# A change to a kernel

A Trainium2 kernel in Tile for eight cores. Each change is traced through the code before it is run; then its result is given, and at the end why.

## The inputs

From the reference program:

~~~python
kernel_name = 'mk_prb_d1_jaxref_r8_314585'
~~~

The reference program's inputs, by name, type and shape, before any split over the cores:

~~~text
L0_attn_x: bfloat16 [4, 1024, 256]
L0_attn_W_kvd: bfloat16 [256, 64]
L0_attn_b_kvd: bfloat16 [64]
L0_attn_W_ku: bfloat16 [64, 2048]
L0_attn_b_ku: bfloat16 [2048]
L0_attn_W_vu: bfloat16 [64, 2048]
L0_attn_b_vu: bfloat16 [2048]
L0_attn_W_kr: bfloat16 [64, 1024]
L0_attn_b_kr: bfloat16 [1024]
L0_attn_W_qd: bfloat16 [256, 192]
L0_attn_b_qd: bfloat16 [192]
L0_attn_W_qu: bfloat16 [192, 2048]
L0_attn_b_qu: bfloat16 [2048]
L0_attn_W_qr: bfloat16 [192, 1024]
L0_attn_b_qr: bfloat16 [1024]
L0_attn_W_o: bfloat16 [2048, 256]
L0_attn_b_o: bfloat16 [256]
L0_ffn_weight: bfloat16 [256, 256]
L0_ffn_bias: bfloat16 [256]
~~~

## The kernel

This version passes the check below.

~~~python
import numpy as np
import concourse.bass as bass
import concourse.tile as tile
from concourse import mybir
F32 = mybir.dt.float32
F16 = mybir.dt.float16
BF = mybir.dt.bfloat16
I32 = mybir.dt.int32
ACT = mybir.ActivationFunctionType
ALU = mybir.AluOpType
AX = mybir.AxisListType
PSUM = bass.MemoryType.PSUM
ALL = [list(range(8))]
def input_shard_spec():
    hb = "hbm"
    return {
        "L0_attn_x": (("core_a", "core_b"), None, None),
        "L0_attn_W_ku": (None, hb),
        "L0_attn_b_ku": (hb,),
        "L0_attn_W_vu": (None, hb),
        "L0_attn_b_vu": (hb,),
        "L0_attn_W_kr": (None, hb),
        "L0_attn_b_kr": (hb,),
        "L0_attn_W_qu": (None, hb),
        "L0_attn_b_qu": (hb,),
        "L0_attn_W_qr": (None, hb),
        "L0_attn_b_qr": (hb,),
        "L0_attn_W_o": (hb, None),
    }
def _tables():
    inv = 1.0 / 10000.0 ** (np.arange(0, 64, 2) / 64.0)
    ang = inv[:, None] * np.arange(1024)[None, :]
    c, s = np.cos(ang), np.sin(ang)
    cos = np.concatenate([c, c, c, c], 0).astype(np.float16)
    sin = np.concatenate([-s, s, -s, s], 0).astype(np.float16)
    return np.stack([cos, sin], 1)
def kernel(tc, ins, outs):
    nc = tc.nc
    g = lambda n: ins["L0_attn_" + n]
    out = outs[0]
    sc = float(1.0 / np.sqrt(192.0))
    ET = mybir.EngineType
    tabs_d = nc.inline_tensor(_tables(), name="ropetab")
    perm_d = nc.inline_tensor(np.eye(128, dtype=np.float16)[np.arange(128) ^ 32], name="perm")
    with (
        tc.tile_pool(name="cst", bufs=1) as cst,
        tc.tile_pool(name="wrk", bufs=2) as wrk,
        tc.tile_pool(name="pp", bufs=3) as pp,
        tc.tile_pool(name="psS", bufs=1, space=PSUM) as psS,
    ):
        S_, A_, V_, G_, T_ = nc.sync, nc.scalar, nc.vector, nc.gpsimd, nc.tensor
        PS = psS.tile([128, 8, 512], F32, name="PS")
        SS = [PS[:, 2 * j:2 * j + 2, :].rearrange("p b k -> p (b k)") for j in range(2)]
        cz = PS[:, 7, :]
        ring = [0]
        def mb():
            ring[0] ^= 1
            return PS[:, 4 + ring[0], :]
        def v3(ap, k, dt=F32):
            return ap.bitcast(dt).rearrange("p (b k) -> p b k", k=k)
        def c4(n=4):
            return v3(cz[:, 0:65 * n], 65)
        xr = g("x")[0].rearrange("(t p) c -> p t c", p=128)
        xt = [cst.tile([128, 4, 256], BF, name=f"xt{h}") for h in range(2)]
        permt = cst.tile([128, 128], F16, name="permt")
        idt = cst.tile([128, 128], F16, name="idt")
        wcat = cst.tile([128, 2, 256], BF, name="wcat")
        wkv = cst.tile([128, 1024], BF, name="wkv")
        wqua = cst.tile([128, 1024], BF, name="wqua")
        wqub = cst.tile([64, 1024], BF, name="wqub")
        browa = cst.tile([10, 128], BF, name="browa")
        browb = cst.tile([16, 128], BF, name="browb")
        wq1 = cst.tile([128, 512], BF, name="wq1")
        wq2 = cst.tile([128, 512], BF, name="wq2")
        wkr = cst.tile([128, 512], BF, name="wkr")
        tabs = cst.tile([128, 2, 1024], F16, name="tabs")
        wo = cst.tile([128, 8, 256], BF, name="wo")
        wf = cst.tile([128, 2, 256], BF, name="wf")
        bo = cst.tile([128, 2, 256], BF, name="bo")
        row = lambda ap, p=128: ap.rearrange("(t p) -> t p", p=p)
        S_.dma_start(xt[0][:, 0:2, :], xr[:, 0:2, :])
        A_.dma_start(xt[0][:, 2:4, :], xr[:, 2:4, :])
        A_.dma_start(permt[:], perm_d[:, :])
        A_.preload_act_table(ACT.Sqrt)
        S_.dma_start(wqua[:], g("W_qu")[0:128, :])
        S_.dma_start(wkv[0:64, :], g("W_ku")[:, :])
        S_.dma_start(wkv[64:128, :], g("W_vu")[:, :])
        S_.dma_start(wcat[:, :, 0:192], g("W_qd").rearrange("(k p) c -> p k c", p=128))
        S_.dma_start(wcat[:, :, 192:256], g("W_kvd").rearrange("(k p) c -> p k c", p=128))
        S_.dma_start(wqub[:], g("W_qu")[128:192, :])
        V_.memset(idt[:].bitcast(F32), 0.0)
        warm = cst.tile([128, 512], F16, name="warm")
        V_.memset(warm[:].bitcast(F32), 0.0)
        for _ in range(8):
            T_.matmul(PS[:, 6, :], warm[:, 0:128], warm[:], start=True, stop=True)
        G_.affine_select(idt[:], idt[:], pattern=[[-1, 128]], compare_op=ALU.not_equal, fill=1.0, base=0,
                         channel_multiplier=1)
        G_.dma_start(browa[0:1, :], row(g("b_qd")[0:128]))
        G_.dma_start(browa[1:2, 0:64], row(g("b_qd")[128:192], 64))
        G_.dma_start(browa[1:2, 64:128], row(g("b_kvd"), 64))
        G_.dma_start(browa[6:10, :], row(g("b_kr")))
        G_.dma_start(browa[2:6, :], row(g("b_qr")))
        G_.dma_start(browb[0:8, :], row(g("b_qu")))
        G_.dma_start(browb[8:16, :], row(g("b_vu")))
        S_.dma_start(xt[1][:], xr[:, 4:8, :])
        S_.dma_start(wkr[64:128, :], g("W_kr")[:, :])
        S_.dma_start(wq1[:], g("W_qr")[0:128, :])
        S_.dma_start(wq2[0:64, :], g("W_qr")[128:192, :])
        S_.dma_start(tabs[:, :, 0:512], tabs_d[:, :, 0:512])
        S_.dma_start(tabs[:, :, 512:1024], tabs_d[:, :, 512:1024])
        id16, perm = idt[:], permt[:]
        idb = cst.tile([128, 128], BF, name="idb")
        cmask = cst.tile([128, 128], BF, name="cmask")
        mhalf = cst.tile([128, 4], F32, name="mhalf")
        a1 = cst.tile([128, 4, 2, 64], F16, name="a1")
        a2 = cst.tile([128, 4, 2, 64], F16, name="a2")
        xnT = [cst.tile([128, 2, 512], F16, name=f"xnT{h}") for h in range(2)]
        m0 = [cst.tile([128, 512], F16, name=f"m0_{h}") for h in range(2)]
        m1 = [cst.tile([128, 512], F16, name=f"m1_{h}") for h in range(2)]
        KQ = [cst.tile([128, 8, 2, 512], F16, name=f"KQ{h}") for h in range(2)]
        Vt = [cst.tile([128, 4, 65], F16, name=f"Vt{h}") for h in range(2)]
        bT = cst.tile([128, 10], F32, name="bT")
        bTh = cst.tile([128, 16], BF, name="bTh")
        bqr = cst.tile([128, 4], F32, name="bqr")
        wkvT = cst.tile([128, 8, 128], BF, name="wkvT")
        wquTa = cst.tile([128, 8, 128], BF, name="wquTa")
        wquTb = cst.tile([128, 8, 64], BF, name="wquTb")
        lb = cst.tile([128, 4], F32, name="lb")
        Mt = cst.tile([128, 4, 256], F16, name="Mt")
        bwT = cst.tile([128, 2, 256], F16, name="bwT")
        bsum = cst.tile([128, 256], F32, name="bsum")
        bias2 = cst.tile([128, 256], F32, name="bias2")
        xb = [cst.tile([128, 4, 256], F32, name=f"xb{h}") for h in range(2)]
        a1v = a1[:].rearrange("p t e k -> p t (e k)")
        a2v = a2[:].rearrange("p t e k -> p t (e k)")
        eps = cst.tile([128, 1], F32, name="eps")
        V_.memset(eps[:], 1e-5)
        V_.memset(mhalf[:], -0.5)
        V_.memset(wq2[64:128, :].bitcast(F32), 0.0)
        V_.memset(wkr[0:64, :].bitcast(F32), 0.0)
        V_.memset(a2[64:128].rearrange("p a b c -> p (a b c)").bitcast(F32), 0.0)
        V_.memset(cmask[:], 0.0)
        for h in range(2):
            V_.memset(Vt[h][:, :, 64:65], 1.0)
        class LN:
            def __init__(s, h):
                s.h = h
            def stats(s, lo, hi):
                if lo == 0:
                    s.st = wrk.tile([128, 4, 6], F32, name="st")
                for t in range(lo, hi):
                    V_.bn_stats(s.st[:, t, :], xt[s.h][:, t, :])
            def rstd(s):
                s.mv = wrk.tile([128, 4, 2], F32, name="mv")
                for t in range(4):
                    V_.bn_aggr(s.mv[:, t, :], s.st[:, t, :])
                ve = wrk.tile([128, 4], F32, name="ve")
                s.rs = wrk.tile([128, 4], F32, name="rs")
                if s.h == 0:
                    A_.activation(ve[:], s.mv[:, :, 1], ACT.Sqrt, bias=eps[:])
                    V_.reciprocal(s.rs[:], ve[:])
                    A_.preload_act_table(ACT.Exp)
                    return
                V_.tensor_scalar_add(ve[:], s.mv[:, :, 1], 1e-5)
                G_.tensor_tensor(s.rs[:], ve[:], mhalf[:], op=ALU.pow)
            def scale(s, eng, lo=0, hi=4):
                if lo == 0:
                    s.xn = wrk.tile([128, 4, 256], F16, name="xn")
                for t in range(lo, hi):
                    eng.tensor_scalar(s.xn[:, t, :], xt[s.h][:, t, :], s.mv[:, t, 0:1], s.rs[:, t:t + 1],
                                     op0=ALU.subtract, op1=ALU.mult)
            def tr(s):
                px = v3(mb(), 512, F16)
                for t in range(4):
                    for k in range(2):
                        T_.transpose(px[:, k, t * 128:(t + 1) * 128], s.xn[:, t, k * 128:(k + 1) * 128], id16)
                V_.tensor_copy(xnT[s.h][:], px)
        def proj(h, m):
            pq = mb()
            for k in range(2):
                T_.matmul(pq, wcat[:, k, m * 128:(m + 1) * 128], xnT[h][:, k, :], start=(k == 0), stop=(k == 1))
            if m == 1:
                if h == 0:
                    V_.tensor_scalar_add(m1[h][:], pq, bT[:, 1:2])
                else:
                    A_.activation(m1[h][:], pq, ACT.Identity, bias=bT[:, 1:2])
                KTv = KQ[h][:, :, 0, :].rearrange("p (t e) s -> p t e s", e=2)
                src = m1[h][64:128, :].unsqueeze(1).broadcast_to([64, 4, 512])
                S_.dma_start(KTv[64:128, :, 0, :], src)
                S_.dma_start(KTv[0:64, :, 1, :], src)
            else:
                A_.activation(m0[h][:], pq, ACT.Identity, bias=bT[:, 0:1])
        def vals(h, b):
            pv = v3(b[:, 0:256], 128, F16)
            for b in range(4):
                T_.transpose(pv[:, b, :], m1[h][:, b * 128:(b + 1) * 128], id16)
            V_.tensor_copy(Vt[h][:, :, 0:64], pv[:, :, 64:128])
        class Prep:
            def __init__(s, h, t):
                s.h, s.t = h, t
                s.cs = slice(t * 128, (t + 1) * 128)
                tb = tabs[:, :, h * 512:(h + 1) * 512].unsqueeze(2).broadcast_to([128, 2, 2, 512])
                s.cos, s.sin = tb[:, 0], tb[:, 1]
            def key(s):
                s.r = wrk.tile([128, 2, 512], F16, name="raw", bufs=4)
                p = mb()
                T_.matmul(p, wkr[:, s.cs], m1[s.h][:], start=True, stop=True)
                A_.activation(s.r[:, 0, :], p, ACT.Identity, bias=bT[:, 6 + s.t:7 + s.t])
            def qry(s, first=False, p=None, swap=True):
                p = mb() if p is None else p
                T_.matmul(p, wq1[:, s.cs], m0[s.h][:], start=True, stop=False)
                T_.matmul(p, wq2[:, s.cs], m1[s.h][:], start=False, stop=True)
                if first:
                    V_.tensor_scalar(s.r[:, 1, :], p, sc, bqr[:, s.t:s.t + 1], op0=ALU.mult, op1=ALU.add)
                else:
                    A_.activation(s.r[:, 1, :], p, ACT.Identity, bias=bqr[:, s.t:s.t + 1], scale=sc)
                s.w = wrk.tile([128, 2, 512], F16, name="sw", bufs=4)
                s.rc = wrk.tile([128, 2, 512], F16, name="rc", bufs=4)
                if not first:
                    G_.tensor_mul(s.rc[:], s.r[:], s.cos)
                if swap and not first:
                    for a, b in ((0, 32), (32, 0), (64, 96), (96, 64)):
                        S_.dma_start(s.w[a:a + 32], s.r[b:b + 32])
            def lat(s, direct, pl=None):
                pl = mb() if pl is None else pl
                T_.matmul(pl, a1v[:, s.t], m0[s.h][:], start=True, stop=False)
                T_.matmul(pl, a2v[:, s.t], m1[s.h][:], start=False, stop=True)
                o, e = KQ[s.h][0:64, 2 * s.t + 1, 1, :], KQ[s.h][64:128, 2 * s.t, 1, :]
                if direct:
                    A_.activation(e, pl[64:128], ACT.Identity, bias=lb[64:128, s.t:s.t + 1], scale=sc)
                    A_.activation(o, pl[0:64], ACT.Identity, bias=lb[0:64, s.t:s.t + 1], scale=sc)
                else:
                    tmp = wrk.tile([128, 512], F16, name="lat")
                    A_.activation(tmp[:], pl, ACT.Identity, bias=lb[:, s.t:s.t + 1], scale=sc)
                    S_.dma_start(o, tmp[0:64])
                    S_.dma_start(e, tmp[64:128])
            def fast(s):
                pw = SS[1].rearrange("p (j k) -> p j k", j=2)
                for j in range(2):
                    T_.matmul(pw[:, j, :], perm, s.r[:, j, :], start=True, stop=True)
                V_.tensor_mul(s.rc[:], s.r[:], s.cos)
                V_.tensor_scalar_mul(lb[:], cz[:, 16:20], sc)
                V_.tensor_mul(s.w[:], pw, s.sin)
            def swap(s, banks):
                for j, p in enumerate(banks):
                    T_.matmul(p, perm, s.r[:, j, :], start=True, stop=True)
                    V_.tensor_mul(s.w[:, j, :], p, s.sin[:, j, :])
            def rope(s, direct, eng, swe=None):
                (swe or eng).tensor_mul(s.w[:], s.w[:], s.sin)
                s.add(direct, eng)
            def add(s, direct, eng):
                e, o = KQ[s.h][0:64, 2 * s.t, :, :], KQ[s.h][64:128, 2 * s.t + 1, :, :]
                if direct:
                    V_.tensor_add(e, s.rc[0:64], s.w[0:64])
                    eng.tensor_add(o, s.rc[64:128], s.w[64:128])
                else:
                    ra = wrk.tile([128, 2, 512], F16, name="ra")
                    eng.tensor_add(ra[:], s.rc[:], s.w[:])
                    S_.dma_start(e, ra[0:64])
                    S_.dma_start(o, ra[64:128])
        def outw(j):
            pm = v3(mb(), 256)
            for h in range(4 * j, 4 * j + 4):
                t, e = h // 2 - 2 * j, h % 2
                T_.matmul(pm[e * 64:(e + 1) * 64, t, :], wkvT[:, h, 64:128], wo[:, h, :], start=True, stop=True)
            A_.copy(Mt[:, 2 * j:2 * j + 2, :], pm)
        def outb():
            pb = mb()[:, 0:256]
            for h in range(8):
                T_.matmul(pb, bTh[:, 8 + h:9 + h].broadcast_to([128, 128]), wo[:, h, :],
                          start=(h == 0), stop=(h == 7))
            V_.scalar_tensor_tensor(bias2[:], pb, 2.0, bsum[:], op0=ALU.mult, op1=ALU.add)
        def resid(h):
            G_.tensor_add(xb[h][:], xt[h][:], bias2[:].unsqueeze(1).broadcast_to([128, 4, 256]))
        bwn = cst.tile([128, 2, 256], F16, name="bwn")
        def ffnw():
            al = cst.tile([128, 2], F32, name="al")
            V_.tensor_reduce(al[:], wf[:], axis=AX.X, op=ALU.add, apply_absolute_value=True)
            V_.tensor_scalar_mul(al[:], al[:], 1.0 / 512.0)
            G_.tensor_scalar(bwn[:], wf[:], 0.0, 2.0, op0=ALU.is_ge, op1=ALU.mult)
            for t in range(2):
                G_.tensor_scalar(bwn[:, t, :], bwn[:, t, :], 1.0, al[:, t:t + 1], op0=ALU.subtract, op1=ALU.mult)
        def ffnt():
            p = v3(mb()[:, 0:256], 256, F16)
            for k in range(2):
                for t in range(2):
                    T_.transpose(p[:, k, t * 128:(t + 1) * 128], bwn[:, t, k * 128:(k + 1) * 128], id16)
            V_.tensor_copy(bwT[:], p)
        every = [cst.tile([128, 8, 256], BF, name=f"ev{i}") for i in range(8)]
        mine = [cst.tile([128, 256], BF, name=f"mi{i}") for i in range(8)]
        cn = [cst.tile([128, 8, 64], F16, name=f"cn{i}") for i in range(8)]
        units = []
        class Unit:
            def __init__(s, *parts):
                s.parts, s.nh, s.n, o = [], 0, 0, 0
                for i, heads in parts:
                    heads = list(heads)
                    nk = 128 * (i + 1)
                    st = 512 if i == 2 else nk
                    s.parts.append((i, heads, o, st, nk, s.nh, s.n))
                    o += st * len(heads)
                    s.nh += len(heads)
                    s.n += (i + 1) * len(heads)
                s.i, s.heads = s.parts[0][0], s.parts[0][1]
            def score(s, i, h, dst, lo, hi):
                hf, ii = i // 4, i % 4
                q = KQ[hf][:, h, 1, ii * 128:(ii + 1) * 128]
                cuts = [lo] + [c for c in (512,) if lo < c < hi] + [hi]
                for a, b in zip(cuts, cuts[1:]):
                    diag = b == 128 * (i + 1)
                    T_.matmul(dst[:, a - lo:b - lo], q, KQ[a // 512][:, h, 0, a % 512:a % 512 + b - a],
                              start=True, stop=not diag)
                    if diag:
                        T_.matmul(dst[:, b - lo - 128:b - lo], idb[:], cmask[:], start=False, stop=True)
            def scores(s):
                s.S = SS[s.b]
                for i, heads, o, st, nk, e0, b0 in s.parts:
                    for h in heads:
                        s.score(i, h, s.S[:, o:o + nk], 0, nk)
                        o += st
            def half(s, j):
                w, b = s.n * 64, s.bk[j]
                j = sorted(s.bk).index(b)
                s.score(s.i, s.heads[0], PS[:, b, 0:w], j * w, j * w + w)
            def whole(s):
                a, b = sorted(s.bk)
                if b == a + 1:
                    return [PS[:, a:b + 1, 0:s.n * 64]]
                return [PS[:, j:j + 1, 0:s.n * 64] for j in (a, b)]
            def rowmax(s):
                s.nm = wrk.tile([128, 8], F32, name="nm", bufs=4)
                if s.bk:
                    w = s.whole()
                    for j, v in enumerate(w):
                        V_.tensor_reduce(s.nm[:, j:j + 1], v, axis=AX.XY, op=ALU.max, negate=True)
                    if len(w) > 1:
                        V_.tensor_tensor(s.nm[:, 0:1], s.nm[:, 0:1], s.nm[:, 1:2], op=ALU.min)
                    return
                for i, heads, o, st, nk, e0, b0 in s.parts:
                    n = len(heads)
                    v = s.S[:, o:o + n * st].rearrange("p (e k) -> p e k", k=st)[:, :, 0:nk]
                    V_.tensor_reduce(s.nm[:, e0:e0 + n], v, axis=AX.X, op=ALU.max, negate=True)
            def exp(s):
                s.P = pp.tile([128, 8, 128], F16, name="P")
                if s.bk:
                    w = s.whole()
                    P = s.P[:, 0:s.n, :].rearrange("p b k -> p (b k)").rearrange("p (v j k) -> p v j k", v=len(w),
                                                                                 k=s.n * 64)
                    for j, v in enumerate(w):
                        A_.activation(P[:, j], v, ACT.Exp, bias=s.nm[:, 0:1])
                    return
                for i, heads, o, st, nk, e0, b0 in s.parts:
                    for e in range(len(heads)):
                        A_.activation(s.P[:, b0:b0 + i + 1, :].rearrange("p b k -> p (b k)"), s.S[:, o:o + nk],
                                      ACT.Exp, bias=s.nm[:, e0 + e:e0 + e + 1])
                        o, b0 = o + st, b0 + i + 1
            def tr(s, split, tiles):
                tiles = [t() for t in tiles]
                m = (s.n + (s is units[-1])) // 2 if split else 5 * s.n // 8
                s.Tp = [(tiles[0], 0, m), (tiles[-1], m, s.n)]
                for Tp, lo, hi in s.Tp:
                    for b in range(lo, hi):
                        T_.transpose(Tp[:, b, :], s.P[:, b, :], id16)
            def copy(s):
                s.PT = pp.tile([128, 8, 128], F16, name="PT")
                for (Tp, lo, hi), f in zip(s.Tp, (V_.tensor_copy, A_.copy)):
                    f(s.PT[:, lo:hi, :], Tp[:, lo:hi, :])
            def pv(s, ctx, c0):
                for i, heads, o, st, nk, e0, b0 in s.parts:
                    for e in range(len(heads)):
                        for b in range(i + 1):
                            T_.matmul(ctx[:, c0, :], s.PT[:, b0 + b, :], Vt[b // 4][:, b % 4, :],
                                      start=(b == 0), stop=(b == i))
                        c0, b0 = c0 + 1, b0 + i + 1
        def norm(ctx, dsts):
            lo, hi = dsts[0][0], dsts[-1][1]
            rl = wrk.tile([128, 4], F32, name="rl", bufs=4)
            V_.reciprocal(rl[:, lo:hi], ctx[:, lo:hi, 64])
            def mul():
                for a, b, dst in dsts:
                    V_.tensor_mul(dst, ctx[:, a:b, 0:64],
                                  rl[:, a:b].unsqueeze(2).broadcast_to([128, b - a, 64]))
            return mul
        class Out:
            def __init__(s, cc, i):
                s.cc, s.i, s.hf, s.ii = cc, i, i // 4, i % 4
            po = cz[:, 256:512]
            def ffn(s):
                for k in range(2):
                    T_.matmul(s.po, xnT[s.hf][:, k, s.ii * 128:(s.ii + 1) * 128], bwT[:, k, :],
                              start=(k == 0), stop=False)
            def tr(s, lo=0, hi=4, tile=None):
                s.pt = tile() if tile else v3(s.po, 128, F16)
                cnf = cn[s.i][:].rearrange("p h k -> p (h k)")
                for t in range(lo, hi):
                    T_.transpose(s.pt[:, t, :], cnf[:, t * 128:(t + 1) * 128], id16)
            def evac(s, lo=0, hi=4, eng=None):
                if lo == 0:
                    s.cT = wrk.tile([128, 4, 128], F16, name="cT")
                (eng or A_.copy)(s.cT[:, lo:hi, :], s.pt[:, lo:hi, :])
            def mm(s, lo=0, hi=4):
                for t in range(lo, hi):
                    T_.matmul(s.po, s.cT[:, t, :], Mt[:, t, :], start=False, stop=(t == 3))
            def send(s):
                i, cc = s.i, s.cc
                V_.scalar_tensor_tensor(mine[i][:], xb[s.hf][:, s.ii, :], 0.5, s.po, op0=ALU.mult, op1=ALU.add)
                cc.remote_dma_broadcast_einops(every[i][:], mine[i][:], remote_sem=cc.sems[i],
                                               repeat="R p f -> S p R f")
            def fin(s, last=False):
                i, cc = s.i, s.cc
                cc.wait_inc(cc.sems[i], 16, acquire=[every[i][:]])
                o = wrk.tile([128, 4, 256], BF, name="o")
                ev = every[i][:].rearrange("p (b e) c -> p b e c", e=2)
                dst = out[:, i * 128:(i + 1) * 128, :].rearrange("b p c -> p b c")
                for eng, q, lo, hi in ((V_, S_, 0, 2), (V_, A_, 2, 4)) if last else ((G_, S_, 0, 4),):
                    eng.tensor_add(o[:, lo:hi], ev[:, lo:hi, 0, :], ev[:, lo:hi, 1, :])
                    q.dma_start(dst[:, lo:hi], o[:, lo:hi])
        def body(cc):
            L0, L1 = LN(0), LN(1)
            V_.tensor_copy(idb[:], id16)
            L0.stats(0, 4)
            L0.rstd()
            G_.affine_select(cmask[:], cmask[:], pattern=[[-1, 128]], compare_op=ALU.is_ge,
                             fill=-1.0e9, base=0, channel_multiplier=1)
            G_.dma_start(wo[:], g("W_o").rearrange("(h d) c -> d h c", d=128))
            G_.dma_start(wf[:], ins["L0_ffn_weight"].rearrange("(t p) c -> p t c", p=128))
            G_.dma_start(bo[:, 0, :], g("b_o")[:].partition_broadcast(128))
            G_.dma_start(bo[:, 1, :], ins["L0_ffn_bias"][:].partition_broadcast(128))
            G_.tensor_add(bsum[:], bo[:, 0, :], bo[:, 1, :])
            def wtr(src, dst, n, b, copy):
                p = PS[:, b, :].bitcast(BF)[:, 0:8 * n].rearrange("p (h k) -> p h k", k=n)
                for h in range(8):
                    T_.transpose(p[:, h, :], src[:, h * 128:(h + 1) * 128], idb[0:n, 0:n])
                copy(dst[:], p)
            def btr(src, n, dst):
                p = cz[:, 0:n // 2].bitcast(BF)
                T_.transpose(p, src[:], idb[0:n, 0:n])
                V_.tensor_copy(dst[:], p)
            L0.scale(V_)
            wtr(wqua, wquTa, 128, 0, A_.copy)
            L0.tr()
            wtr(wkv, wkvT, 128, 2, A_.copy)
            btr(browa, 10, bT)
            btr(browb, 16, bTh)
            V_.tensor_scalar_mul(bqr[:], bT[:, 2:6], sc)
            proj(0, 1)
            proj(0, 0)
            wtr(wqub, wquTb, 64, 3, V_.tensor_copy)
            pr = {(h, t): Prep(h, t) for h in range(2) for t in range(4)}
            q, q2 = pr[0, 0], pr[0, 1]
            L1.stats(0, 2)
            q.key()
            q.qry(first=True)
            pa = SS[0].rearrange("p (j t e k) -> p j t e k", j=2, t=4, e=2)
            pl = cz[:, 16:20]
            for h in range(8):
                T_.matmul(pa[:, 0, h // 2, 1 - h % 2, :], wquTa[:, h, :], wkvT[:, h, 0:64], start=True, stop=True)
            for h in range(8):
                T_.matmul(pa[0:64, 1, h // 2, 1 - h % 2, :], wquTb[:, h, :], wkvT[:, h, 0:64], start=True, stop=True)
            for h in range(8):
                e = 1 - h % 2
                T_.matmul(pl[e * 64:(e + 1) * 64, h // 2:h // 2 + 1], wkvT[:, h, 0:64], bTh[:, h:h + 1],
                          start=True, stop=True)
            A_.copy(a1[:], pa[:, 0])
            A_.copy(a2[0:64], pa[0:64, 1])
            q.fast()
            q.lat(True)
            q2.key()
            q2.qry(p=cz, swap=False)
            q2.lat(False, PS[:, 6, :])
            q.add(True, V_)
            for t in range(4):
                hs = [2 * t, 2 * t + 1]
                units[len(units):] = [Unit((3, hs)), Unit((2, hs)), Unit((1, hs), (0, hs))]
            n1 = len(units)
            K0 = n1 + 2
            order = (5, 6, 7, 4)
            for i, hs in ((5, (0, 1, 2, 3)), (6, (0, 1, 2, 3)), (5, (4, 5, 6, 7)), (6, (4, 5, 6, 7)),
                          (7, range(8)), (4, range(8))):
                units[len(units):] = [Unit((i, [h])) for h in hs]
            N = len(units)
            for k in range(N):
                units[k].b, j = k % 2, 2 * (k - K0)
                units[k].bk = (j % 5, (j + 1) % 5) if k >= K0 + 2 else None
            done = {i: max(k for k in range(N) if units[k].i == i) for i in order}
            nop = lambda: (lambda: None)
            xy, zz, pe, md = [], {}, {}, {}
            K = lambda h, t: (lambda: pr[h, t].key())
            Q = lambda h, t: (lambda: pr[h, t].qry())
            L = lambda h, t: (lambda: pr[h, t].lat(False))
            R = lambda h, t, d, e: (lambda: pr[h, t].rope(d, e))
            P = lambda h, t: [K(h, t), Q(h, t), L(h, t)]
            early = {0: [L(0, 2), K(0, 3)], 1: [Q(0, 3), L(0, 3)]}
            xy += [lambda: outw(0), lambda: outw(1), lambda: proj(1, 1), lambda: proj(1, 0), K(1, 0), Q(1, 0), L(1, 0)]
            xy += [lambda: vals(1, mb())] + P(1, 1) + P(1, 2) + P(1, 3) + [outb, ffnt]
            zz = {0: [lambda: pr[0, 1].add(True, V_), lambda: vals(0, cz)],
                  2: [R(0, 2, False, V_), L1.tr], 3: [ffnw],
                   11: [R(1, 2, False, G_)], 12: [R(1, 3, False, G_)],
                  10: [lambda: resid(0)], 18: [lambda: resid(1)]}
            yy = {8: [R(1, 0, False, V_)], 9: [R(1, 1, False, V_)],3: [lambda: pr[0, 3].rope(False, G_, V_)]}
            outs_ = {i: Out(cc, i) for i in range(8)}
            def at(n, f):
                zz.setdefault(n, []).append(f)
            for j, i in enumerate((3, 2, 1, 5, 6, 0, 7)):
                o, e = outs_[i], n1 + 1 + 4 * j
                at(e, o.tr)
                at(e, o.evac)
                at(e + 1, o.ffn)
                at(e + 1, o.mm)
                md[e + 2] = o.send
                at(e + 4, lambda o=o: o.fin())
            o = outs_[order[-1]]
            TB = [lambda b=b: v3(PS[:, b, :], 128, F16) for b in range(8)]
            x, y = units[N - 2].bk
            fb, = set(range(5)) - set(units[N - 2].bk) - set(units[N - 1].bk)
            def part():
                o.po = PS[:, fb, 256:512]
                o.ffn()
                o.mm(0, 2)
            at(N - 3, lambda: o.tr(0, 2, TB[fb]))
            at(N - 3, lambda: o.evac(0, 2))
            at(N - 2, part)
            def finish(k):
                u = units[k]
                if k < n1:
                    ctx = c4()
                    u.pv(ctx, 0)
                    return lambda: norm(ctx, [(e0, e0 + len(hs), cn[i][:, hs[0]:hs[0] + len(hs), :])
                                              for i, hs, o, st, nk, e0, b0 in u.parts])
                h, ctx = u.heads[0], c4()
                if k == N - 1:
                    ctx = v3(PS[:, 6, 0:260], 65)
                u.pv(ctx, h % 4)
                lo, hi = {N - 3: (0, 2), N - 2: (2, 3), N - 1: (3, 4)}.get(k, (0, 4 if h % 4 == 3 else 0))
                if hi:
                    return lambda: norm(ctx, [(lo, hi, cn[u.i][:, h // 4 * 4 + lo:h // 4 * 4 + hi, :])])
                return lambda: (lambda: None)
            pr[0, 2].key()
            units[0].scores()
            L1.stats(2, 4)
            units[0].rowmax()
            pr[0, 2].qry()
            units[1].scores()
            units[1].rowmax()
            q2.swap([PS[:, 6, :], cz])
            units[0].exp()
            for k in range(K0):
                units[k + 1].exp()
                for f in early.get(k, []):
                    f()
                units[k].tr(False, TB[6:7])
                units[k + 2].scores()
                units[k].copy()
                for f in yy.get(k, []):
                    f()
                units[k + 2].rowmax()
                if k == 0:
                    L1.rstd()
                    L1.scale(G_)
                if xy and k > 1:
                    xy.pop(0)()
                (finish(k - 1) if k else nop)()()
                if xy and k > 1:
                    xy.pop(0)()
                for f in zz.get(k, []):
                    f()
            assert not xy
            units[K0 + 2].half(0)
            for k in range(K0, N - 1):
                units[k + 1].exp()
                if k in md:
                    md[k]()
                if k + 2 < N:
                    units[k + 2].half(1)
                    units[k + 2].rowmax()
                if k + 3 < N:
                    units[k + 3].half(0)
                units[k].tr(True, TB[5:7])
                nrm = finish(k - 1)
                units[k].copy()
                nrm()()
                for f in zz.get(k, []):
                    f()
            units[N - 1].tr(True, [TB[x], TB[5]])
            units[N - 1].copy()
            o.tr(2, 3, TB[y])
            o.evac(2, 3)
            finish(N - 2)()()
            finish(N - 1)()()
            o.tr(3, 4, TB[y])
            o.evac(3, 4, V_.tensor_copy)
            o.mm(2, 4)
            o.send()
            o.fin(True)
        with tc.collective(replica_groups=ALL, shared_outs=[e[:] for e in every], sems=8) as cc:
            with tc.manual_schedule(engines={ET.PE, ET.Activation, ET.DVE, ET.Pool}):
                body(cc)
~~~

## The check

Each version is built for the chip and then run in the instruction-level simulator with its race detector on. The run must end, and the outputs must be finite and agree with the reference within bounds. A version can fail by a data race, a semaphore race, a deadlock, NaN or inf, wrong values, a read of memory that it has not written, or a refusal by the build. The simulator fills memory that was never written with NaN and refuses most reads of bytes that still belong to an earlier tile. Tile gives a tile its slot at its first write; tiles of one tag take their slots in the order in which the code first writes them, while other ready work may be reordered; a deadlock over slots is found when the kernel is built.

## Change 1, to the kernel above

~~~diff
--- before.py
+++ after.py
@@ -264,11 +264,19 @@
                 t, e = h // 2 - 2 * j, h % 2
                 T_.matmul(pm[e * 64:(e + 1) * 64, t, :], wkvT[:, h, 64:128], wo[:, h, :], start=True, stop=True)
             A_.copy(Mt[:, 2 * j:2 * j + 2, :], pm)
+        ob = cst.tile([128, 2], F16, name="ob")
         def outb():
+            pb = mb()[:, 0:2]
+            for c in range(2):
+                for h in range(8):
+                    T_.matmul(pb[:, c:c + 1], wo[:, h, c * 128:(c + 1) * 128], bTh[:, 8 + h:9 + h],
+                              start=(h == 0), stop=(h == 7))
+            V_.tensor_copy(ob[:], pb)
+        def outb2():
             pb = mb()[:, 0:256]
-            for h in range(8):
-                T_.matmul(pb, bTh[:, 8 + h:9 + h].broadcast_to([128, 128]), wo[:, h, :],
-                          start=(h == 0), stop=(h == 7))
+            for c in range(2):
+                T_.matmul(pb[:, c * 128:(c + 1) * 128], ob[:, c:c + 1].broadcast_to([128, 128]), id16,
+                          start=True, stop=True)
             V_.scalar_tensor_tensor(bias2[:], pb, 2.0, bsum[:], op0=ALU.mult, op1=ALU.add)
         def resid(h):
             G_.tensor_add(xb[h][:], xt[h][:], bias2[:].unsqueeze(1).broadcast_to([128, 4, 256]))
@@ -492,7 +500,7 @@
             P = lambda h, t: [K(h, t), Q(h, t), L(h, t)]
             early = {0: [L(0, 2), K(0, 3)], 1: [Q(0, 3), L(0, 3)]}
             xy += [lambda: outw(0), lambda: outw(1), lambda: proj(1, 1), lambda: proj(1, 0), K(1, 0), Q(1, 0), L(1, 0)]
-            xy += [lambda: vals(1, mb())] + P(1, 1) + P(1, 2) + P(1, 3) + [outb, ffnt]
+            xy += [lambda: vals(1, mb())] + P(1, 1) + P(1, 2) + P(1, 3) + [outb, lambda: (outb2(), ffnt())]
             zz = {0: [lambda: pr[0, 1].add(True, V_), lambda: vals(0, cz)],
                   2: [R(0, 2, False, V_), L1.tr], 3: [ffnw],
                    11: [R(1, 2, False, G_)], 12: [R(1, 3, False, G_)],
~~~

### Trace

1. Diff, in order.
 - Hunk 1a: a new constant `ob`, `[128, 2]` F16, in pool `cst`.
 - Hunk 1b: `outb` becomes sixteen matmuls into columns 0 and 1 of one `mb()` bank (4 or 5), then a `tensor_copy` to `ob`. It no longer writes `bias2`.
 - Hunk 1c: a new `outb2` makes two matmuls into 256 columns of the next `mb()` bank, with `ob` and `id16` as operands, then the `scalar_tensor_tensor` that writes `bias2`.
 - Hunk 2: the last two entries of `xy` change from `outb, ffnt` to `outb, lambda: (outb2(), ffnt())`. No semaphore and no pool tag of another tile is touched.

2. `ob`, space and name. It adds 4 bytes per partition before padding, so a space sum is not needed. It is created at kernel level ahead of `outb`, and both functions close over it. Its only writer is `V_.tensor_copy(ob[:], pb)` and its only reader is `outb2`. `outb` comes one entry earlier in `xy`, so that read follows its write and Tile supplies the cross-engine wait.

3. `outb` arithmetic. The stationary operand is `wo[:, h, c * 128:(c + 1) * 128]`, with K = 128 rows (d) and M = 128 columns. The moving operand is `bTh[:, 8 + h:9 + h]`, K = 128, N = 1. Matmul is `lhsT.T @ rhs`, so `pb[m, c]` is the sum over h and d of `wo[d, h, 128c + m] * bTh[d, 8 + h]`. That is the element of the output-bias row at column 128c + m, stored down the partitions. Both operands are BF and the result is fp32, so the shapes and types agree.

4. Does the second group's `start` damage the first column, both being in one bank? The trips run c = 0, h = 0..7, and then c = 1, h = 0..7. At c = 1, h = 0 the flag clears bits over the whole 2 KiB bank. As the Trainium skill's page on PSUM states, only bits are cleared and data stays. The c = 0 sum is complete by then and is never added to again. Column 0 survives.

5. `outb2` arithmetic. The stationary operand `ob[:, c:c+1].broadcast_to([128, 128])` holds `ob[k, c]` for every m; the moving operand is the identity. The output at `[m, n]` is `ob[n, c]`, the same on all partitions, placed at columns 128c + n. This equals the old row broadcast apart from one F16 rounding, a relative error near 5e-4. Both operands are F16. The two `start=True` matmuls write disjoint columns with no accumulation, so the bank's bits do no harm. The value written to `bias2` is right.

6. Bank ring. The total of `mb()` calls rises by one. `outb` takes one bank, `outb2` the other, `ffnt` the first again. `ffnt` reuses the bank that `tensor_copy(ob)` read, and that copy must precede `outb2`'s matmuls, so PE is already behind it. Later phases name `TB[5:7]` and banks 0 to 4 directly rather than by ring parity. Parity shift therefore has no fixed partner to break.

7. When do the entries run? The list has seven entries in the first line (0 to 6), then `vals` at 7, `P(1, 1)` at 8–10, `P(1, 2)` at 11–13, `P(1, 3)` at 14–16, `outb` at 17 and the last at 18: 19 in all, as before. Pops begin with `if xy and k > 1`, two per trip. Trip k = 2 pops 0 and 1; k = 6 pops 8 and 9; k = 9 pops 14 and 15; k = 10 pops 16 and 17; k = 11 pops 18. `K0 = n1 + 2 = 14`, so `assert not xy` still holds.

8. Who reads `bias2`, and when? `resid(h)` does: `G_.tensor_add(xb[h][:], xt[h][:], bias2[:]...)`. It is placed by `10: [lambda: resid(0)], 18: [lambda: resid(1)]`. Within a trip the order is pop, `finish(k - 1)`, pop, then `for f in zz.get(k, [])`. In the old version trip 10's second pop was `outb`, which wrote `bias2`, and `resid(0)` followed in the same trip. That margin was exactly nothing.

9. In the new version trip 10's second pop writes only `ob`. Then `zz[10]` issues `resid(0)`, which reads all 256 columns of `bias2`. The write of `bias2` is in entry 18, the first pop of trip 11. Is there an earlier writer? `bias2 = cst.tile([128, 256], F32, name="bias2")` is followed by no memset or DMA; the only write is in `outb2`. Could the scheduler move the read later? The dependence is tracked from code order, where the read precedes the write, and `manual_schedule` covers Pool and DVE. The later write would at most be held behind the read. So `resid(0)` reads a tile that has no write at all, and by the slot rule not even a slot.

10. Consequence of that read. `xb[0]` feeds `send` for tiles 0 to 3, so the unwritten bytes, NaN in the simulator, would go to the output if the read were let through. `resid(1)` at trip 18 comes after trip 11 and is sound.

11. Forecast. The algebra, the bank use and the F16 rounding all hold. The deferral of `bias2` to trip 11 leaves `resid(0)` in trip 10 reading it before its first write, on every schedule. The first failure should be the read of never-written memory itself; NaN downstream is the second form of the same fault. No race or deadlock comes ahead of it.

Verdict before the run: it reads memory that it has not written, or goes out of bounds (chance of passing: 3 in 100).

### Result

The version read memory that it had not written, or went out of bounds.

~~~text
concourse.bass_interp.WorkerFailure: Worker process crashed during simulation: 1 (exit code 1), 2 (exit code 1), 3 (exit code 1), 4 (exit code 1), 5 (exit code 1), 6 (exit code 1), 7 (exit code 1), 8 (exit code 1)
Worker 1 raised RuntimeError: Attempt to read data for sbuf tensor bias2_186 (id: 49) accessed memory that's uninitialized
(The other workers' errors are in this exception's `raised`, and on stderr.)
~~~

## Trying a fix

Step 9 found it: `bias2_186`, the tile `bias2`, is read by `resid(0)` in trip 10, while `outb2` writes it in trip 11. The repair can put that read after the pop; moving `resid(0)` to `zz[11]` keeps the two-stage product and every pop.

~~~diff
--- before.py
+++ after.py
@@ -504,6 +504,6 @@
             zz = {0: [lambda: pr[0, 1].add(True, V_), lambda: vals(0, cz)],
                   2: [R(0, 2, False, V_), L1.tr], 3: [ffnw],
-                   11: [R(1, 2, False, G_)], 12: [R(1, 3, False, G_)],
-                  10: [lambda: resid(0)], 18: [lambda: resid(1)]}
+                   11: [R(1, 2, False, G_), lambda: resid(0)], 12: [R(1, 3, False, G_)],
+                  18: [lambda: resid(1)]}
             yy = {8: [R(1, 0, False, V_)], 9: [R(1, 1, False, V_)],3: [lambda: pr[0, 3].rope(False, G_, V_)]}
             outs_ = {i: Out(cc, i) for i in range(8)}
~~~

Trip 11 pops `outb2` before its `zz` entries, so `resid(0)` now follows the write of all 256 columns of `bias2`. The first reader of `xb[0]` is the send for tile 3, in `md[15]`, four trips later. No pop, bank or tile changes. The remaining risk is a fault in the new matmuls that the crash hid, such as the one-column groups or the F16 rounding; both looked sound in the trace. Chance of passing: 93 in 100.

The patched version passed the check.

The run confirms that `resid(0)` was the reader at fault and that the split product, with `ob` in F16, agrees within the bounds in the simulator; the patched version was not run on a chip. The patch cures the fault and keeps both stages. It gives up only the place of `resid(0)` in trip 10. Calling `outb2` right after `outb` in entry 17 would also put the write first.

## Why change 1 failed

The rule that decides the case comes from the message: the bytes of a tile that a `tensor_add` reads must be written before it reads them. A tracked dependence follows code order, so it cannot supply a write that the code issues later. Before the change, `outb` itself wrote `bias2` just ahead of `resid(0)` in trip 10.

On a chip, not run, the wrong order would also do harm: `xb[0]` would take whatever bytes lay there, and `send` adds half of it into the output of tiles 0 to 3.

The trace in hindsight. The forecast was right. Steps 7 to 9 decided it by counting pops and finding `resid(0)` ahead of the only write.

Step 9's "no write at all" should be no earlier write, since `outb2` writes `bias2` in trip 11. The step also goes too far with "by the slot rule not even a slot": that rule gives the slot at the first write, and the failure reported is of uninitialized memory, not of a missing slot.

Step 6's "no fixed partner to break" holds: after `outb`, only `outb2` and `ffnt` call `mb()`, and the step names both. The patched version keeps the extra `mb()` call in trip 11, and it passed in the simulator.

To carry over. When a function in a work list is split in two and its final write moves to a later entry, find where in code order that write is now issued and check that it still comes before every reader, those keyed to a fixed trip included.
